# A change to a kernel

A Trainium2 kernel in raw Bass. Each change is traced through the code before it is run; then its result is given, and at the end why.

## The inputs

From the reference program:

~~~python
kernel_name = 'mk_adj_resnorm_d2_adj_r2_f394a6'
~~~

The reference program's inputs, by name, type and shape:

~~~text
x: float32 [8, 1024, 256]
adj: int32 [8, 1024, 1024]
L0_gnn_W: float32 [256, 256]
L0_gnn_b: float32 [256]
L0_gnn_attn: float32 [256, 256]
L1_gnn_attn_w: float32 [3, 512]
L1_gnn_attn_b: float32 [3]
L1_gnn_W1: float32 [3, 256, 1024]
L1_gnn_b1: float32 [3, 1024]
L1_gnn_W2: float32 [3, 1024, 256]
L1_gnn_b2: float32 [3, 256]
L1_gnn_g1: float32 [3, 256]
L1_gnn_beta1: float32 [3, 256]
L1_gnn_g2: float32 [3, 256]
L1_gnn_beta2: float32 [3, 256]
~~~

## The kernel

This version passes the check below. Parts that the changes do not touch are left out, as marked.

~~~python
from contextlib import ExitStack
import concourse.bass as bass
from concourse import mybir
P = 128
F32 = mybir.dt.float32
F32R = mybir.dt.float32r
BF16 = mybir.dt.bfloat16
I32 = mybir.dt.int32
ALU = mybir.AluOpType
ACT = mybir.ActivationFunctionType
MASKED = -1.0e30
LOWEST = -3.0e38
EPS = 1e-5
SLOPE = 0.2
BANK = 512
MASKS = 3
G_RING = 3
P_RING = 6
LEAD = 3
VS = 3
def shapes(x, w1):
    B, N, D = x.shape
    F = w1.shape[2]
    return B, N, D, F, N // P, D // P, F // P
def split_product(pe, out, hi_lo_left, hi_lo_right, start, stop):
    (left_hi, left_lo), (right_hi, right_lo) = hi_lo_left, hi_lo_right
    pe.matmul(out, left_hi, right_hi, start=start, stop=False)
    pe.matmul(out, left_lo, right_hi, start=False, stop=False)
    return pe.matmul(out, left_hi, right_lo, start=False, stop=stop)
def wait_alone(eng, passed, *waits):
    for sem, value in waits:
        eng.wait_ge(sem, value)
    eng.sem_inc(passed, 1)
def make_identity(pool, ident, done):
    pool.memset(ident[:, :], 0.0).then_inc(done, 1)
    pool.wait_ge(done, 1)
    pool.affine_select(out=ident[:, :], in_=ident[:, :], compare_op=ALU.not_equal, fill=1.0,
                       base=0, pattern=[[-1, P]], channel_multiplier=1).then_inc(done, 1)
def first_stage(nc, x, adj, W, bias, attn, aw0, x1_dram, mask_dram, w1, xr, s_next_x, uv):
    B, N, D, _, NT, KD, _ = shapes(x, w1)
    NC = N // BANK
    TC = BANK // P
    DE = D + 2
    AR = 2
    PJ = 4 * NC * KD
    SCORED = 3 * NC * KD
    assert PJ == 2 * NT and B % 2 == 0 and NT % 2 == 0
    with ExitStack() as ctx:
        def sb(name, shape, dt=F32):
            return ctx.enter_context(nc.sbuf_tensor("a_" + name, shape, dt))
        def sem(name):
            return ctx.enter_context(nc.semaphore("a_" + name))
# ... lines 53 to 85 left out
        S = [ctx.enter_context(nc.psum_tensor(f"a_S{i}", [P, N], F32)) for i in range(2)]
        PT = ctx.enter_context(nc.psum_tensor("a_PT", [P, N], F32))
        O = ctx.enter_context(nc.psum_tensor("a_O", [P, BANK], F32))
        J = ctx.enter_context(nc.psum_tensor("a_J", [P, BANK], F32))
# ... lines 90 to 107 left out
        s_t = sem("masked")
# ... lines 109 to 124 left out
        s_uv = sem("uv")
        LN = 5
        def batches(emit):
            for b in range(B):
                emit(b, b % 2, b == 0, b == B - 1)
        def bank(b, p):
            return O if b == 0 and p % 2 == 1 else J
# ... lines 132 to 134 left out
            def load_adj(b, k):
                sp.dma_start(adj_t[:, k % AR, :], adj[b, k * P:(k + 1) * P, :]).then_inc(s_adj[k % AR], 16)
            def load_xs(b):
                sp.dma_start(xs[:, :, :], x[b].rearrange("(t p) d -> p t d", p=P)).then_inc(s_xs, 16)
            def load_xr(b, par):
                sp.dma_start(xr[:, par, :, :], x[b].rearrange("(t p) d -> p t d", p=P)).then_inc(s_xr, 16)
            def store_mask(b, k):
                sp.dma_start(mask_dram[b * NT + k], mask1[:, k % 2, :]).then_inc(s_mst[k % 2], 16)
            def store_x1(b, k):
                sp.wait_ge(s_ln, LN * (NT * b + k + 1))
                sp.dma_start(x1_dram[b * NT + k], xo[:, k % 2, :]).then_inc(s_st[k % 2], 16)
# ... lines 146 to 211 left out
            def deviation(b, k):
                n = NT * b + k
                i = k % 2
                pool.wait_ge(s_ln, LN * n + 4)
                pool.tensor_tensor(ve[:, i:i + 1], mv[:, i, 1:2], eps[:, :], ALU.add).then_inc(s_rs, 1)
                pool.wait_ge(s_rs, 2 * n + 1)
                pool.tensor_tensor(rstd[:, i:i + 1], ve[:, i:i + 1], half[:, :], ALU.pow).then_inc(s_rs, 1)
            for k in range(3):
                mask1_tile(0, k, k < 2)
            def emit(b, par, first, last):
                for k in range(NT):
                    if not (last and k + 3 >= NT):
                        mask1_tile(b + (k + 3) // NT, (k + 3) % NT, False)
                    if not (first and k == 0):
                        deviation(b + (k - 1) // NT, (k - 1) % NT)
# ... lines 227 to 250 left out
            def softmax_exp(b, k):
                act.wait_ge(s_nm, NT * b + k + 1)
                act.activation(t[k % 2][:, :], t[k % 2][:, :], ACT.Exp, bias=nmx[:, k % 2:k % 2 + 1]).then_inc(s_p, 1)
            def transposed_hi(b, k, start):
                if not start:
                    act.wait_ge(s_pv, NT * b + k - 1)
                for g in range(2):
                    act.wait_ge(s_tr, 2 * (NT * b + k) + g + 1)
                    gs = slice(g * BANK, (g + 1) * BANK)
                    act.activation(pT[k % 2][0][:, gs], PT[:, gs], ACT.Copy).then_inc(s_thi, 1)
            def scaled(b, k, start):
                n = NT * b + k
                i = k % 2
                act.wait_ge(s_rinv, n + 1)
                if not start:
                    act.wait_ge(s_ln, LN * (n - 2) + 1)
                act.activation(z[:, i, :], O[:, 0:D], ACT.Copy, scale=rinv[:, i:i + 1]).then_inc(s_z, 1)
            def elu_exp(b, k):
                act.wait_ge(s_neg, NT * b + k + 1)
                act.activation(neg[:, k % 2, :], neg[:, k % 2, :], ACT.Exp).then_inc(s_ex, 1)
# ... lines 271 to 294 left out
        def _(dve):
# ... lines 296 to 321 left out
            def mask0_tile(b, k, start):
                dve.wait_ge(s_adj[k % AR], 16 * (NT // AR * b + k // AR + 1))
                if not start:
                    dve.wait_ge(s_t, NT * b + k - 1)
                dve.tensor_scalar(mask0[:, k % 2, :], adj_t[:, k % AR, :], 0.0, MASKED, ALU.is_equal, ALU.mult)\
                   .then_inc(s_mask0, 1)
            def masked_scores(b, k, start):
# ... lines 329 to 335 left out
                dve.tensor_tensor_reduce(out=t[i][:, :], in0=S[i][:, :], in1=mask0[:, i, :], scale=1.0, scalar=LOWEST,
                                         op0=ALU.add, op1=ALU.max, accum_out=mx[:, i:i + 1]).then_inc(s_t, 1)
                dve.wait_ge(s_t, n + 1)
                dve.tensor_scalar(nmx[:, i:i + 1], mx[:, i:i + 1], -1.0, None, ALU.mult).then_inc(s_nm, 1)
            def transposed_lo(b, k):
                for g in range(2):
                    dve.wait_ge(s_thi, 2 * (NT * b + k) + g + 1)
                    gs = slice(g * BANK, (g + 1) * BANK)
                    dve.tensor_tensor(pT[k % 2][1][:, gs], PT[:, gs], pT[k % 2][0][:, gs].bitcast(F32),
                                      ALU.subtract).then_inc(s_tlo, 1)
            def inverse_sum(b, k):
                n = NT * b + k
                dve.wait_ge(s_pv, n + 1)
                dve.reciprocal(rinv[:, k % 2:k % 2 + 1], O[:, D:D + 1]).then_inc(s_rinv, 1)
            def negative_part(b, k, start):
                n = NT * b + k
                dve.wait_ge(s_z, n + 1)
                if not start:
                    dve.wait_ge(s_ln, LN * (n - 1) + 2)
                dve.tensor_scalar(neg[:, k % 2, :], z[:, k % 2, :], 0.0, None, ALU.min).then_inc(s_neg, 1)
            def residual_stats(b, par, k, start):
                n = NT * b + k
# ... lines 358 to 362 left out
                dve.wait_ge(s_z, n + 1)
                dve.scalar_tensor_tensor(y[:, i, :], z[:, i, :], 0.0, xr[:, par, k, :], ALU.max, ALU.add).then_inc(s_ln, 1)
                dve.wait_ge(s_ln, LN * n + 1)
                dve.wait_ge(s_ex, n + 1)
# ... lines 367 to 371 left out
            def norm(b, k, start):
# ... lines 373 to 377 left out
                if n >= 2:
                    dve.wait_ge(s_uv, 2 * (n - 1))
                dve.tensor_scalar(xo[:, i, :], y[:, i, :], mv[:, i, 0:1], rstd[:, i:i + 1], ALU.subtract,
                                  ALU.mult).then_inc(s_ln, 1)
            def projections(b, k):
                n = NT * b + k
                if n == 0:
                    dve.wait_ge(s_aw, 32)
                dve.wait_ge(s_ln, LN * (n + 1))
                for j in range(2):
                    if n >= 1:
                        dve.wait_ge(s_uv, 2 * n - 1 + j)
                    dve.scalar_tensor_tensor(prod[:, j, :], xo[:, k % 2, :], 1.0, aw[:, j, :], ALU.mult, ALU.mult,
                                             accum_out=uv[:, NC * b + k // TC, j, k % TC:k % TC + 1]).then_inc(s_uv, 1)
            mask0_tile(0, 0, True)
            mask0_tile(0, 1, True)
# ... lines 394 to 431 left out
        def _(pe):
# ... lines 433 to 469 left out
            def scores(b, par, j, start):
# ... lines 471 to 473 left out
                if not start:
                    pe.wait_ge(s_t, n - 1)
                ts = slice(j * P, (j + 1) * P)
                for c in range(NC):
# ... lines 478 to 525 left out
def layer_buffers(nc, ctx, x, w1, rows, s_rows, uv):
    B, N, D, F, NT, KD, KF = shapes(x, w1)
    L = Layers()
    def sb(name, shape, dt=F32):
        return ctx.enter_context(nc.sbuf_tensor(name, shape, dt))
    def ps(name, shape):
        return ctx.enter_context(nc.psum_tensor(name, shape, F32))
    def sem(name):
        return ctx.enter_context(nc.semaphore(name))
    LAYERS = w1.shape[0]
    DE = D + 2
    TC = BANK // P
    L.ident = sb("ident", [P, P])
    L.half = sb("half", [P, TC])
    L.minus = sb("minus", [P, TC])
    L.eps = sb("eps", [P, TC])
    L.w = sb("w", [P, KF, 4, D], F32R)
    L.b1 = sb("b1", [P, LAYERS, KF])
    L.g1 = sb("g1", [P, LAYERS, KD])
    L.be1 = sb("be1", [P, LAYERS, KD])
    L.b2 = sb("b2", [P, LAYERS, KD])
    L.b2_parts = sb("b2_parts", [P, LAYERS, KD, 2], F32R)
    L.shift = sb("shift", [P, LAYERS, KD])
    L.b1_less = sb("b1_less", [P, LAYERS, KF])
    L.g2 = sb("g2", [P, D])
    L.be2 = sb("be2", [P, D])
    L.aw = sb("aw", [P, 2, D])
    L.ab = sb("ab", [P, LAYERS])
    L.uv = uv
    L.x = rows
    L.x_hi = sb("x_hi", [P, 2, NT, DE], F32R)
    L.x_lo = sb("x_lo", [P, 2, NT, D], F32R)
    L.mask = [sb(f"mask{i}", [P, N], BF16) for i in range(MASKS)]
    L.maskT = sb("maskT", [P, NT, BANK], BF16)
    L.spare = sb("spare", [P, N], BF16)
    L.ub = sb("ub", [P, 2, NT])
    L.vcol = sb("vcol", [P, NT])
    L.v8 = sb("v8", [P, VS, NT])
    L.v2 = sb("v2", [P, VS, NT])
    L.top = sb("top", [P, 2, NT])
    L.z = sb("z", [P, NT])
    L.small = sb("small", [P, 2, NT])
    L.m = sb("m", [P, NT])
    L.rcol = sb("rcol", [P, 2, NT])
    L.vrow = sb("vrow", [P, 2, N])
    L.rrow = sb("rrow", [P, 2, 2, BANK])
    L.t = sb("t", [P, NT, BANK])
    L.pT = [sb("pT_hi", [P, P_RING, BANK], F32R), sb("pT_lo", [P, P_RING, BANK], F32R)]
    L.rinv = sb("rinv", [P, TC])
    L.u = sb("u", [P, TC, D])
    L.st = sb("st", [P, TC, 6])
    L.mv = sb("mv", [P, TC, 2])
    L.ve = sb("ve", [P, TC])
    L.rstd = sb("rstd", [P, TC])
    L.nmr = sb("nmr", [P, TC])
    L.h = sb("h", [P, KD, BANK])
    L.h_hi = sb("h_hi", [P, KD, BANK], F32R)
    L.h_lo = sb("h_lo", [P, KD, BANK], F32R)
    L.g = sb("g", [P, 2, BANK])
    L.g_hi = sb("g_hi", [P, G_RING, BANK], F32R)
    L.g_lo = sb("g_lo", [P, G_RING, BANK], F32R)
    L.st2 = sb("st2", [P, TC, 6])
    L.mv2 = sb("mv2", [P, TC, 2])
    L.ve2 = sb("ve2", [P, TC])
    L.rstd2 = sb("rstd2", [P, TC])
    L.nmr2 = sb("nmr2", [P, TC])
    L.nm = sb("nm", [P, TC])
    L.nm2 = sb("nm2", [P, TC])
    L.prod = sb("prod", [P, 2, D])
    L.xo = sb("xo", [P, TC, D])
    L.x1 = sb("x1", [P, TC, D])
    L.A = ps("A", [P, TC, BANK])
    L.G = [ps(f"G{i}", [P, BANK]) for i in range(2)]
    L.Y = ps("Y", [P, TC, D])
    L.s_ident = sem("ident")
    L.s_consts = sem("consts")
    L.s_ones = sem("ones")
    L.s_columns = sem("columns")
    L.s_ab_in = sem("ab_in")
    L.s_b2 = sem("b2_parts")
    L.s_fold = sem("b2_folded")
    L.s_b1 = sem("b1_less")
    L.s_g2_in = sem("g2_in")
    L.s_aw_in = sem("aw_in")
    L.s_w_in = [sem(f"w_in{i}") for i in range(2)]
    L.s_raw_in = sem("raw_in")
    L.s_raw_hi = sem("raw_hi")
    L.s_raw_lo = sem("raw_lo")
    L.s_split_out = sem("split_out")
    L.s_split_in = sem("split_in")
    L.s_w_hi = sem("w_hi")
    L.s_w_lo = sem("w_lo")
    L.s_x_hi = sem("x_hi")
    L.s_x_lo = sem("x_lo")
    L.s_vprep = sem("vprep")
    L.s_vrowT = sem("vrowT")
    L.s_vrow = sem("vrow")
    L.s_top = sem("top")
    L.s_cols = sem("cols")
    L.s_rrowT = sem("rrowT")
    L.s_rrow = sem("rrow")
    L.s_t = sem("t")
    L.s_tm = [sem(f"tm{i}") for i in range(4)]
    L.s_exp = sem("exp")
    L.s_lo = sem("lo")
    L.s_agg = sem("agg")
    L.s_rinv = sem("rinv")
    L.s_u = sem("u")
    L.s_st = sem("st")
    L.s_mv = sem("mv")
    L.s_rs = sem("rs")
    L.s_n1 = sem("n1")
    L.s_hT = sem("hT")
    L.s_h = sem("h")
    L.s_h_lo = sem("h_lo")
    L.s_ffn1 = sem("ffn1")
    L.s_gelu = sem("gelu")
    L.s_g_lo = sem("g_lo")
    L.s_ffn2 = sem("ffn2")
    L.s_st2 = sem("st2")
    L.s_mv2 = sem("mv2")
    L.s_rs2 = sem("rs2")
    L.s_n2 = sem("n2")
    L.s_scaled = sem("scaled")
    L.s_uv = sem("uv")
    L.s_xst = sem("xst")
    L.s_x1_in = sem("x1_in")
    L.s_fin = sem("fin")
    L.s_fin_mv = sem("fin_mv")
    L.s_fin_rs = sem("fin_rs")
    L.s_out = sem("out")
    L.s_x_in = s_rows
    L.s_mask = [sem(f"mask_in{i}") for i in range(MASKS)]
    L.s_maskT = [sem(f"maskT_in{i}") for i in range(2)]
    return L
def graph_layers(nc, L, x, rows, out, mask, split, par):
    attn_w, attn_b, W1, b1, W2, b2, g1, be1, g2, be2 = par
    B, N, D, F, NT, KD, KF = shapes(x, W1)
    LAYERS = W1.shape[0]
    DE, TC = D + 2, BANK // P
    NCH = N // BANK
    C = B * NCH
    K = LAYERS * C
    NB = LAYERS * B
    HALF = NT // 2
    COLS = 7 * NCH
    SCORED = ((0, 1), (2,), (3,), (4,), (5,), (6,), (7,), ())
    assert NCH == 2 and NT == NCH * TC and KF == NT and KD == 2
    mask_rows = mask.rearrange("t p n -> (t p) n")
    def layer_of(k):
        return k // C
    def new_layer(k):
        return k % C == 0
    def w1_part(part, f, i):
        return L.w[:, f, 1 - part, i * P:(i + 1) * P]
    def w2_part(part, f):
        return L.w[:, f, 3 - part, :]
    def split_at(k):
        f = k % C - 4
        return [f] if layer_of(k) < LAYERS - 1 and 0 <= f < KF else []
    def rows_made(k):
        return [n for n in ([2] if k == 0 else [(k + 5) // 2] if k % 2 == 1 else []) if n < NB]
    def tops_of(k):
        first = TC * k + NT + NT - 1
        return [r for r in range(first, first + TC) if r < NT * NB]
    with nc.Block() as block:
        @block.sync
        def _(sp):
            def load_x(n):
                if n >= B:
                    sp.wait_ge(L.s_xst, 16 * (NCH * n + NCH - C))
                if n >= 2:
                    sp.wait_ge(L.s_u, TC * NCH * (n - 1))
                    sp.wait_ge(L.s_x_lo, NCH * (n - 1))
                sp.dma_start(L.x[:, n % 2, :, :].rearrange("p (c t) d -> p c t d", c=NCH),
                             rows[NCH * n:NCH * (n + 1)].rearrange("c p t d -> p c t d")).then_inc(L.s_x_in, 16)
            def load_mask(r):
                if r >= NT * NB:
                    return
                if r >= MASKS:
                    sp.wait_ge(L.s_top, r - MASKS + 1)
                sp.dma_start(L.mask[r % MASKS][:, :], mask[r % (NT * B)]).then_inc(L.s_mask[r % MASKS], 16)
            def load_maskT(k, half):
                if k > 0:
                    for g in range(2 * half, 2 * half + 2):
                        sp.wait_ge(L.s_tm[g], 16 * k)
                r = BANK * (k % C)
                sp.dma_start_transpose(L.maskT[:, HALF * half:HALF * (half + 1), :],
                                       mask_rows[r:r + BANK, BANK * half:BANK * (half + 1)]).then_inc(L.s_maskT[half], 16)
            def raw_weights(layer, f, at, sem):
                sp.dma_start(L.x1[:, at, :].rearrange("p (k f) -> p k f", k=KD),
                             W1[layer, :, f * P:(f + 1) * P].rearrange("(k p) f -> p k f", p=P)).then_inc(sem, 16)
                sp.dma_start(L.x1[:, at + 2, :], W2[layer, f * P:(f + 1) * P, :]).then_inc(sem, 16)
            def first_weights(f):
                if f >= 2:
                    sp.wait_ge(L.s_w_lo, f - 1)
                raw_weights(0, f, f % 2, L.s_w_in[f % 2])
            def load_raw(layer, f):
                n = KF * (layer - 1) + f
                if n == 0:
                    sp.wait_ge(L.s_w_lo, KF)
                else:
                    sp.wait_ge(L.s_split_out, 16 * n)
                raw_weights(layer, f, 0, L.s_raw_in)
            def store_split(layer, f):
                sp.wait_ge(L.s_raw_lo, KF * (layer - 1) + f + 1)
                sp.dma_start(split[layer - 1, f], L.x1[:, :, :]).then_inc(L.s_split_out, 16)
            def load_split(layer, f):
                if f == 0:
                    sp.wait_ge(L.s_split_out, 16 * KF * layer)
                sp.wait_ge(L.s_ffn2, KF * (C * layer - 1) + f + 1)
                sp.dma_start(L.w[:, f, :, :].bitcast(F32), split[layer - 1, f]).then_inc(L.s_split_in, 16)
            def load_norm2(layer):
                if layer > 0:
                    sp.wait_ge(L.s_scaled, 2 * C * layer)
                sp.dma_start(L.g2[:, :], g2[layer].partition_broadcast(P)).then_inc(L.s_g2_in, 16)
                sp.dma_start(L.be2[:, :], be2[layer].partition_broadcast(P)).then_inc(L.s_g2_in, 16)
            def load_attention(layer):
                if layer > 1:
                    sp.wait_ge(L.s_uv, 2 * TC * C * (layer - 1))
                for i in range(2):
                    sp.dma_start(L.aw[:, i, :], attn_w[layer, i * D:(i + 1) * D].partition_broadcast(P)).then_inc(L.s_aw_in, 16)
            def load_x1(m):
                if m == K - C:
                    sp.wait_ge(L.s_split_out, 16 * KF * (LAYERS - 1))
                else:
                    sp.wait_ge(L.s_fin, m - (K - C))
                sp.dma_start(L.x1[:, :, :], rows[m - (K - C)]).then_inc(L.s_x1_in, 16)
            def store(m):
                if layer_of(m) == LAYERS - 1:
                    sp.wait_ge(L.s_out, TC * (m - (K - C) + 1))
                    sp.dma_start(out[m - (K - C)], L.xo[:, :, :]).then_inc(L.s_xst, 16)
                else:
                    sp.wait_ge(L.s_scaled, 2 * (m + 1))
                    sp.dma_start(rows[m + C], L.xo[:, :, :]).then_inc(L.s_xst, 16)
            for r in range(MASKS):
                load_mask(r)
            sp.dma_start(L.ab[:, :], attn_b.partition_broadcast(P)).then_inc(L.s_ab_in, 16)
            for half in range(2):
                load_maskT(0, half)
            for r in range(MASKS, NT):
                load_mask(r)
            first_weights(0)
            first_weights(1)
            with nc.allow_non_contiguous_dma("columns of the layers' vectors"):
                for dst, src in ((L.b1, b1), (L.g1, g1), (L.be1, be1), (L.b2, b2)):
                    for layer in range(LAYERS):
                        sp.dma_start(dst[:, layer, :], src[layer].rearrange("(k p) -> p k", p=P)).then_inc(L.s_columns, 16)
            load_norm2(0)
            load_attention(1)
            for half in range(2):
                load_maskT(1, half)
            for r in range(NT, NT + NT - 1 + MASKS):
                load_mask(r)
            for k in range(K + 2):
                tops = tops_of(k)
                if k % 2 == 0 and k < K - 2:
                    load_x(k // 2 + 1)
                if 2 <= k and layer_of(k - 2) == LAYERS - 1:
                    load_x1(k - 2)
                for f in split_at(k):
                    load_raw(layer_of(k) + 1, f)
                for r in tops[:2]:
                    load_mask(r + MASKS)
                arriving = layer_of(k) if k < K and new_layer(k) else 0
                if k == 0:
                    for f in range(2, KF):
                        first_weights(f)
                if arriving:
                    for f in range(3):
                        load_split(arriving, f)
                if k >= 2 and layer_of(k - 2) < LAYERS - 1:
                    store(k - 2)
                if k + 2 < K:
                    load_maskT(k + 2, 0)
                for f in split_at(k):
                    store_split(layer_of(k) + 1, f)
                if arriving:
                    for f in range(3, KF - 3):
                        load_split(arriving, f)
                for r in tops[2:]:
                    load_mask(r + MASKS)
# ... lines 808 to 820 left out
        def _(pool):
# ... lines 822 to 828 left out
            pool.wait_ge(L.s_consts, 3)
            def v_prepare(n):
                slot = NCH * n % C
                both = L.uv[:, slot:slot + NCH, :, :]
                if n >= B:
                    pool.wait_ge(L.s_uv, 2 * TC * (NCH * n + NCH - C))
                if n >= 1:
                    pool.wait_ge(L.s_vrowT, n)
                if n >= 2:
                    pool.wait_ge(L.s_cols, COLS * (n - 1))
                pool.tensor_copy(L.vcol[:, :].rearrange("p (c t) -> p c t", c=NCH), both[:, :, 1, :]).then_inc(L.s_vprep, 1)
                if n == 0:
                    pool.wait_ge(L.s_ab_in, 16)
                pool.tensor_scalar(L.ub[:, n % 2, :].rearrange("p (c t) -> p c t", c=NCH), both[:, :, 0, :],
                                   L.ab[:, n // B:n // B + 1], None, ALU.add).then_inc(L.s_vprep, 1)
                if n >= VS:
                    pool.wait_ge(L.s_t, NT * NCH * (n - VS + 1))
                    pool.wait_ge(L.s_exp, 2 * NT * NCH * (n - VS + 1))
                for dst, by in ((L.v8, 1.0 - SLOPE), (L.v2, SLOPE)):
                    pool.tensor_scalar(dst[:, n % VS, :].rearrange("p (c t) -> p c t", c=NCH), both[:, :, 1, :], by, None,
                                       ALU.mult).then_inc(L.s_vprep, 1)
            def row_columns(n, part):
                done = COLS * n + COLS // NCH * part
                cs = slice(TC * part, TC * (part + 1))
                pool.wait_ge(L.s_top, NT * n + TC * (part + 1))
                if part == 0:
                    pool.wait_ge(L.s_vprep, 4 * (n + 1))
                pool.tensor_tensor(L.z[:, cs], L.ub[:, n % 2, cs], L.top[:, n % 2, cs], ALU.add).then_inc(L.s_cols, 1)
                pool.tensor_scalar(L.small[:, 1, cs], L.ub[:, n % 2, cs], SLOPE, None, ALU.mult).then_inc(L.s_cols, 1)
                pool.wait_ge(L.s_cols, done + 2)
                pool.tensor_scalar(L.small[:, 0, cs], L.z[:, cs], 0.0, 1.0 - SLOPE, ALU.is_ge, ALU.mult).then_inc(L.s_cols, 1)
                pool.wait_ge(L.s_cols, done + 3)
                pool.tensor_scalar(L.small[:, 0, cs], L.small[:, 0, cs], SLOPE, None, ALU.add).then_inc(L.s_cols, 1)
                pool.wait_ge(L.s_cols, done + 4)
                pool.tensor_tensor(L.m[:, cs], L.small[:, 0, cs], L.z[:, cs], ALU.mult).then_inc(L.s_cols, 1)
                pool.wait_ge(L.s_cols, done + 5)
                if n >= 1:
                    pool.wait_ge(L.s_rrowT, NCH * n)
                pool.tensor_tensor(L.rcol[:, 0, cs], L.ub[:, n % 2, cs], L.m[:, cs], ALU.subtract).then_inc(L.s_cols, 1)
                pool.tensor_tensor(L.rcol[:, 1, cs], L.small[:, 1, cs], L.m[:, cs], ALU.subtract).then_inc(L.s_cols, 1)
            def deviation1(k):
                if k >= 1:
                    pool.wait_ge(L.s_n1, TC * k)
                pool.wait_ge(L.s_mv, TC * (k + 1))
                pool.tensor_tensor(L.ve[:, :], L.mv[:, :, 1], L.eps[:, :], ALU.add).then_inc(L.s_rs, 1)
                pool.wait_ge(L.s_rs, 4 * k + 1)
                pool.tensor_tensor(L.rstd[:, :], L.ve[:, :], L.half[:, :], ALU.pow).then_inc(L.s_rs, 1)
                pool.tensor_tensor(L.nm[:, :], L.mv[:, :, 0], L.minus[:, :], ALU.mult).then_inc(L.s_rs, 1)
                pool.wait_ge(L.s_rs, 4 * k + 3)
                pool.tensor_tensor(L.nmr[:, :], L.nm[:, :], L.rstd[:, :], ALU.mult).then_inc(L.s_rs, 1)
# ... lines 879 to 888 left out
            def deviation3(i):
                pool.wait_ge(L.s_fin_mv, TC * (i + 1))
                pool.tensor_tensor(L.ve2[:, :], L.mv2[:, :, 1], L.eps[:, :], ALU.add).then_inc(L.s_fin_rs, 1)
                pool.wait_ge(L.s_fin_rs, 2 * i + 1)
                pool.tensor_tensor(L.rstd2[:, :], L.ve2[:, :], L.half[:, :], ALU.pow).then_inc(L.s_fin_rs, 1)
            def add_masks(k, groups):
                for g in groups:
                    pool.wait_ge(L.s_t, NT * k + 2 * g + 2)
                    pool.wait_ge(L.s_maskT[g // 2], 16 * (k + 1))
                    pool.dma_start(L.t[:, 2 * g:2 * g + 2, :], L.maskT[:, 2 * g:2 * g + 2, :], accum_op=ALU.add).then_inc(L.s_tm[g], 16)
# ... lines 899 to 920 left out
                    add_masks(k + 1, range(3, 4))
        @block.scalar
        def _(act):
            def copy_rows(k, part):
                if part == 0:
                    act.wait_ge(L.s_rrowT, k + 1)
                    if k >= 2:
                        act.wait_ge(L.s_t, NT * (k - 1))
                act.activation(L.rrow[:, part, k % 2, :], L.A[:, part, :], ACT.Copy).then_inc(L.s_rrow, 1)
            def copy_v(n):
                act.wait_ge(L.s_vrowT, n + 1)
                if n >= 2:
                    act.wait_ge(L.s_top, NT * (n - 1))
                act.activation(L.vrow[:, n % 2, :].rearrange("p (c i) -> p c i", c=2), L.A[:, 2:4, :], ACT.Copy).then_inc(L.s_vrow, 1)
            def x_hi(j):
                par, s = j // 2 % 2, TC * (j % 2)
                if j % 2 == 0:
                    act.wait_ge(L.s_x_in, 16 * (j // 2 + 1))
                    act.wait_ge(L.s_ones, 4)
                    if j >= 4:
                        act.wait_ge(L.s_agg, NT * (j - 2))
                act.activation(L.x_hi[:, par, s:s + TC, 0:D], L.x[:, par, s:s + TC, :], ACT.Copy).then_inc(L.s_x_hi, 1)
            def exps(k, j):
                n = NT * k + j
                bias = L.v2[:, k // 2 % VS, j:j + 1]
                act.wait_ge(L.s_tm[j // 2], 16 * (k + 1))
                if n >= P_RING:
                    act.wait_ge(L.s_agg, n - P_RING + 1)
                act.activation(L.pT[0][:, n % P_RING, :], L.t[:, j, :], ACT.Exp, bias=bias).then_inc(L.s_exp, 1)
                act.activation(L.t[:, j, :], L.t[:, j, :], ACT.Exp, bias=bias).then_inc(L.s_exp, 1)
# ... lines 951 to 960 left out
            def n1(k, t):
                if t == 0:
                    act.wait_ge(L.s_rs, 4 * (k + 1))
                act.activation(L.u[:, t, :], L.u[:, t, :], ACT.Identity, bias=L.nmr[:, t:t + 1],
                               scale=L.rstd[:, t:t + 1]).then_inc(L.s_n1, 1)
            def n2(m):
                act.wait_ge(L.s_rs2, 4 * (m + 1))
                if m >= 1:
                    act.wait_ge(L.s_xst, 16 * m)
                for t in range(TC):
                    act.activation(L.xo[:, t, :], L.Y[:, t, :], ACT.Identity, bias=L.nmr2[:, t:t + 1],
                                   scale=L.rstd2[:, t:t + 1]).then_inc(L.s_n2, 1)
            def gelu(m, f):
                n = KF * m + f
                bias = L.b1_less[:, layer_of(m), f:f + 1]
                if new_layer(m) and f == 0:
                    act.wait_ge(L.s_b1, 2 * (layer_of(m) + 1))
                act.wait_ge(L.s_ffn1, n + 1)
                if n >= 2:
                    act.wait_ge(L.s_g_lo, n - 1)
                act.activation(L.g[:, n % 2, :], L.G[f % 2][:, :], ACT.Gelu, bias=bias).then_inc(L.s_gelu, 1)
                if n >= G_RING:
                    act.wait_ge(L.s_ffn2, n - G_RING + 1)
                act.activation(L.g_hi[:, n % G_RING, :], L.G[f % 2][:, :], ACT.Gelu, bias=bias).then_inc(L.s_gelu, 1)
            def first_hi(f):
                act.wait_ge(L.s_w_in[f % 2], 32 * (f // 2 + 1))
                act.activation(L.w[:, f, 1:4:2, :], L.x1[:, f % 2:4:2, :], ACT.Copy).then_inc(L.s_w_hi, 1)
            def raw_hi(layer, f):
                n = KF * (layer - 1) + f
                act.wait_ge(L.s_raw_in, 32 * (n + 1))
                act.activation(L.x1[:, 1:4:2, :].bitcast(F32R), L.x1[:, 0:4:2, :], ACT.Copy).then_inc(L.s_raw_hi, 1)
# ... lines 992 to 1002 left out
            for k in range(K + 2):
# ... lines 1004 to 1011 left out
                    n2(k - 2)
                for f in range(KF):
                    if ffn:
                        gelu(k - 1, f)
                    if f == 2 and k + 2 < K:
                        x_hi(k + 2)
                    if f == 3:
                        for n in rows_made(k):
                            copy_v(n)
                    if f == 4 and k + 2 < K:
                        for part in range(2):
                            copy_rows(k + 2, part)
                    if f in (5, 6) and k < K:
                        for t in (0, 1) if f == 5 else (2, 3):
                            n1(k, t)
                    if f == 1 and k < K:
                        for i in split_at(k):
                            raw_hi(layer_of(k) + 1, i)
# ... lines 1030 to 1036 left out
                        first_hi(f)
        @block.vector
        def _(dve):
            def row_top(r):
                n, s = r // NT, r % NT
                if s == 0:
                    dve.wait_ge(L.s_vrow, n + 1)
                    if n >= 2:
                        dve.wait_ge(L.s_cols, COLS * (n - 1))
                dve.wait_ge(L.s_mask[r % MASKS], 16 * (r // MASKS + 1))
                dve.wait_ge(L.s_top, r)
                dve.tensor_tensor_reduce(out=L.spare[:, :], in0=L.vrow[:, n % 2, :], in1=L.mask[r % MASKS][:, :], scale=1.0, scalar=LOWEST,
                                         op0=ALU.add, op1=ALU.max, accum_out=L.top[:, n % 2, s:s + 1]).then_inc(L.s_top, 1)
            def score(k, j):
                n = NT * k + j
                if j == 0:
                    dve.wait_ge(L.s_rrow, 2 * (k + 1))
                    dve.wait_ge(L.s_vprep, 4 * (k // 2 + 1))
                if k >= 1:
                    dve.wait_ge(L.s_lo, n - NT + 1)
                dve.scalar_tensor_tensor(L.t[:, j, :], L.rrow[:, 0, k % 2, :], L.v8[:, k // 2 % VS, j:j + 1], L.rrow[:, 1, k % 2, :],
                                         ALU.add, ALU.max).then_inc(L.s_t, 1)
            def p_lo(k, j):
                n = NT * k + j
                i = n % P_RING
                dve.wait_ge(L.s_exp, 2 * (n + 1))
                dve.tensor_tensor(L.pT[1][:, i, :], L.t[:, j, :], L.pT[0][:, i, :].bitcast(F32), ALU.subtract).then_inc(L.s_lo, 1)
            def sums(k):
# ... lines 1065 to 1072 left out
                for t in range(TC):
                    dve.scalar_tensor_tensor(L.u[:, t, :], L.A[:, t, 0:D], L.rinv[:, t:t + 1], L.x[:, k // 2 % 2, TC * (k % 2) + t, :],
                                             ALU.mult, ALU.add).then_inc(L.s_u, 1)
            def stats1(k):
                n = TC * k
                for t in range(TC):
                    dve.wait_ge(L.s_u, n + t + 1)
                    dve.bn_stats(L.st[:, t, :], L.u[:, t, :]).then_inc(L.s_st, 1)
                if k >= 1:
# ... lines 1082 to 1085 left out
            def stats2(m):
                n = TC * m
                for t in range(TC):
                    if t == 0:
                        dve.wait_ge(L.s_ffn2, KF * (m + 1))
                    dve.bn_stats(L.st2[:, t, :], L.Y[:, t, :]).then_inc(L.s_st2, 1)
                for t in range(TC):
                    dve.wait_ge(L.s_st2, n + TC * max(0, m - (K - C)) + t + 1)
                    dve.bn_aggr(L.mv2[:, t, :], L.st2[:, t, :]).then_inc(L.s_mv2, 1)
            def scaled(m, step):
# ... lines 1096 to 1105 left out
            def projections(m, tiles):
# ... lines 1107 to 1111 left out
                for t in tiles:
                    for i in range(2):
                        n = 2 * (TC * m + t) + i
                        if n >= 2:
                            dve.wait_ge(L.s_uv, n - 1)
                        dve.scalar_tensor_tensor(L.prod[:, i, :], L.xo[:, t, :], 1.0, L.aw[:, i, :], ALU.mult, ALU.mult,
                                                 accum_out=L.uv[:, slot, i, t:t + 1]).then_inc(L.s_uv, 1)
            def x_lo(j, half):
                par, s = j // 2 % 2, TC * (j % 2) + 2 * half
                if half == 0:
                    dve.wait_ge(L.s_x_hi, j + 1)
                dve.tensor_tensor(L.x_lo[:, par, s:s + 2, :], L.x[:, par, s:s + 2, :], L.x_hi[:, par, s:s + 2, 0:D].bitcast(F32),
                                  ALU.subtract).then_inc(L.s_x_lo, 1)
# ... lines 1125 to 1132 left out
            def h_lo(m):
                for i in range(KD):
                    dve.wait_ge(L.s_h, 2 * (KD * m + i + 1))
                    dve.tensor_tensor(L.h_lo[:, i, :], L.h[:, i, :], L.h_hi[:, i, :].bitcast(F32), ALU.subtract).then_inc(L.s_h_lo, 1)
            def g_lo(m, f):
                n = KF * m + f
                dve.wait_ge(L.s_gelu, 2 * (n + 1))
                dve.tensor_tensor(L.g_lo[:, n % G_RING, :], L.g[:, n % 2, :], L.g_hi[:, n % G_RING, :].bitcast(F32),
                                  ALU.subtract).then_inc(L.s_g_lo, 1)
            def final_sum(m):
                i = m - (K - C)
                dve.wait_ge(L.s_x1_in, 16 * (i + 1))
                dve.wait_ge(L.s_scaled, 2 * (m + 1))
                dve.tensor_tensor(L.xo[:, :, :], L.xo[:, :, :], L.x1[:, :, :], ALU.add).then_inc(L.s_fin, 1)
# ... lines 1147 to 1155 left out
            def final_norm(m):
                i = m - (K - C)
                dve.wait_ge(L.s_fin_rs, 2 * (i + 1))
                for t in range(TC):
                    dve.tensor_scalar(L.xo[:, t, :], L.xo[:, t, :], L.mv2[:, t, 0:1], L.rstd2[:, t:t + 1], ALU.subtract,
                                      ALU.mult).then_inc(L.s_out, 1)
            def first_lo(f):
                dve.wait_ge(L.s_w_hi, f + 1)
                dve.tensor_tensor(L.w[:, f, 0:4:2, :], L.x1[:, f % 2:4:2, :], L.w[:, f, 1:4:2, :].bitcast(F32),
                                  ALU.subtract).then_inc(L.s_w_lo, 1)
            def raw_lo(layer, f):
                dve.wait_ge(L.s_raw_hi, KF * (layer - 1) + f + 1)
                dve.tensor_tensor(L.x1[:, 0:4:2, :].bitcast(F32R), L.x1[:, 0:4:2, :], L.x1[:, 1:4:2, :],
                                  ALU.subtract).then_inc(L.s_raw_lo, 1)
# ... lines 1170 to 1257 left out
        def _(pe):
            pe.wait_ge(L.s_ident, 2)
            pe.wait_ge(L.s_ones, 4)
            def v_row(n):
                pe.wait_ge(L.s_vprep, 4 * n + 1)
                for s in range(NT):
                    mm = pe.transpose(L.A[:, 2 + s // TC, s % TC * P:(s % TC + 1) * P], L.vcol[:, s:s + 1].to_broadcast([P, P]),
                                      L.ident[:, :])
                mm.then_inc(L.s_vrowT, 1)
            def r_rows(k):
                pe.wait_ge(L.s_cols, COLS // NCH * (k + 1))
                for part in range(2):
                    for t in range(TC):
                        s = TC * (k % 2) + t
                        mm = pe.transpose(L.A[:, part, t * P:(t + 1) * P], L.rcol[:, part, s:s + 1].to_broadcast([P, P]), L.ident[:, :])
                mm.then_inc(L.s_rrowT, 1)
            def transpose_n1(m):
                pe.wait_ge(L.s_n1, TC * (m + 1))
                if m >= 1:
                    pe.wait_ge(L.s_gelu, 2 * KF * m)
                for i in range(KD):
                    for t in range(TC):
                        mm = pe.transpose(L.G[i][:, t * P:(t + 1) * P], L.u[:, t, i * P:(i + 1) * P], L.ident[:, :])
                    mm.then_inc(L.s_hT, 1)
            def aggregate(k):
                par = k // 2 % 2
                if k >= 1:
                    pe.wait_ge(L.s_u, TC * k)
                pe.wait_ge(L.s_vrow, 2 if k == 0 else min(k // 2 + 3, NB))
                pe.wait_ge(L.s_rrow, 2 * min(k + 2, K))
                pe.wait_ge(L.s_x_lo, min(k + 2, K) // 2 * 4)
                for j in range(NT):
                    n = NT * k + j
                    pe.wait_ge(L.s_lo, n + 1)
                    for t in range(TC):
                        ts = slice(t * P, (t + 1) * P)
# ... lines 1294 to 1322 left out
            def up(m, f):
                n = KF * m + f
                if f >= 2:
                    pe.wait_ge(L.s_gelu, 2 * (n - 1))
                else:
                    pe.wait_ge(L.s_h_lo, KD * (m + 1))
                for i in range(KD):
                    mm = split_product(pe, L.G[f % 2][:, :], (w1_part(0, f, i), w1_part(1, f, i)),
                                       (L.h_hi[:, i, :], L.h_lo[:, i, :]), i == 0, i == KD - 1)
                mm.then_inc(L.s_ffn1, 1)
            def down(m, f):
                n = KF * m + f
                pe.wait_ge(L.s_g_lo, n + 1)
                last = f == KF - 1
                for t in range(TC):
                    ts = slice(t * P, (t + 1) * P)
                    hi, lo = L.g_hi[:, n % G_RING, ts], L.g_lo[:, n % G_RING, ts]
                    pe.matmul(L.Y[:, t, :], hi, w2_part(0, f), start=False, stop=False)
                    pe.matmul(L.Y[:, t, :], hi, w2_part(1, f), start=False, stop=False)
                    mm = pe.matmul(L.Y[:, t, :], lo, w2_part(0, f), start=False, stop=last and t % 2 == 1)
                mm.then_inc(L.s_ffn2, 1)
            v_row(0)
            for k in range(2):
                if k == 1:
                    pe.wait_ge(L.s_rrow, 2)
                r_rows(k)
            v_row(1)
            for k in range(K + 1):
# ... lines 1351 to 1358 left out
                    up(k - 1, 0)
                    up(k - 1, 1)
                    residual(k - 1)
                for f in range(KF):
                    if ffn and f + 2 < KF:
                        up(k - 1, f + 2)
                    if f == 1 and k < K:
                        pe.wait_ge(L.s_u, TC * (k + 1))
                        for n in rows_made(k):
                            v_row(n)
                    if f == 2 and k + 2 < K:
                        r_rows(k + 2)
                    if ffn:
                        down(k - 1, f)
def program(nc, x, adj, L0_W, L0_b, L0_attn, attn_w, attn_b, W1, b1, W2, b2, g1, beta1, g2, beta2, out):
    B, N, D, _, NT, _, _ = shapes(x, W1)
    TC = BANK // P
    C = B * N // BANK
    layers = W1.shape[0]
    rows = nc.dram_tensor("rows", (layers * C * TC, P, D), F32, kind="Internal").ap()
    mask = nc.dram_tensor("mask", (B * NT, P, N), BF16, kind="Internal").ap()
    split = nc.dram_tensor("split", (layers - 1, W1.shape[2] // P, P, 4, D), F32, kind="Internal").ap()
    chunks = rows.rearrange("(c t) p d -> c p t d", t=TC)
    out_chunks = out.rearrange("b (c t p) d -> (b c) p t d", t=TC, p=P)
    par = (attn_w, attn_b, W1, b1, W2, b2, g1, beta1, g2, beta2)
    with ExitStack() as ctx:
        x_rows = ctx.enter_context(nc.sbuf_tensor("x_rows", [P, 2, NT, D], F32))
        uv = ctx.enter_context(nc.sbuf_tensor("uv", [P, C, 2, TC], F32))
        s_rows = ctx.enter_context(nc.semaphore("x_in"))
        first_stage(nc, x, adj, L0_W, L0_b, L0_attn, attn_w[0], rows, mask, W1, x_rows, s_rows, uv)
        L = layer_buffers(nc, ctx, x, W1, x_rows, s_rows, uv)
        graph_layers(nc, L, x, chunks, out_chunks, mask, split, par)
_INS = ['x', 'adj', 'L0_gnn_W', 'L0_gnn_b', 'L0_gnn_attn', 'L1_gnn_attn_w', 'L1_gnn_attn_b', 'L1_gnn_W1', 'L1_gnn_b1',
        'L1_gnn_W2', 'L1_gnn_b2', 'L1_gnn_g1', 'L1_gnn_beta1', 'L1_gnn_g2', 'L1_gnn_beta2']
def kernel(**inputs):
    import numpy as _np
    import concourse.bacc as _bacc
    from concourse import mybir as _mybir
    from concourse.bass_utils import run_bass_kernel_spmd as _run
    nc = _bacc.Bacc("TRN2", target_bir_lowering=False, num_devices=1)
    arrays, args = {}, []
    for name in _INS:
        a = _np.ascontiguousarray(inputs[name])
        arrays[f"in_{name}"] = a
        args.append(nc.dram_tensor(f"in_{name}", a.shape, _mybir.dt.from_np(a.dtype), kind="ExternalInput").ap())
    shape = inputs["x"].shape
    args.append(nc.dram_tensor("out_rows", shape, _mybir.dt.float32, kind="ExternalOutput").ap())
    program(nc, *args)
    r = _run(nc, [arrays], core_ids=[0])
    return r.results[0]["out_rows"]
~~~

## The check

Each version is built for the chip and then run in the instruction-level simulator with its race detector on. The run must end, and the outputs must be finite and agree with the reference within bounds. A version can fail by a data race, a semaphore race, a deadlock, NaN or inf, wrong values, a read of memory that it has not written, or a refusal by the build. The simulator fills memory that was never written with NaN and refuses most reads of bytes that still belong to an earlier tile.

## Change 1, to the kernel above

~~~diff
--- before.py
+++ after.py
@@ -620,10 +620,14 @@
     L.s_vprep = sem("vprep")
     L.s_vrowT = sem("vrowT")
     L.s_vrow = sem("vrow")
+    L.s_vline = sem("vline")
+    L.s_vrow_in = [sem(f"vrow_in{i}") for i in range(2)]
     L.s_top = sem("top")
     L.s_cols = sem("cols")
     L.s_rrowT = sem("rrowT")
     L.s_rrow = sem("rrow")
+    L.s_rline = sem("rline")
+    L.s_rrow_in = [sem(f"rrow_in{i}") for i in range(2)]
     L.s_t = sem("t")
     L.s_tm = [sem(f"tm{i}") for i in range(4)]
     L.s_exp = sem("exp")
@@ -658,7 +662,7 @@
     L.s_mask = [sem(f"mask_in{i}") for i in range(MASKS)]
     L.s_maskT = [sem(f"maskT_in{i}") for i in range(2)]
     return L
-def graph_layers(nc, L, x, rows, out, mask, split, par):
+def graph_layers(nc, L, x, rows, out, mask, split, vline, rline, par):
     attn_w, attn_b, W1, b1, W2, b2, g1, be1, g2, be2 = par
     B, N, D, F, NT, KD, KF = shapes(x, W1)
     LAYERS = W1.shape[0]
@@ -685,6 +689,8 @@
         return [f] if layer_of(k) < LAYERS - 1 and 0 <= f < KF else []
     def rows_made(k):
         return [n for n in ([2] if k == 0 else [(k + 5) // 2] if k % 2 == 1 else []) if n < NB]
+    def vprep_steps(n):
+        return 4 * min(n, 2) + 3 * max(n - 2, 0)
     def tops_of(k):
         first = TC * k + NT + NT - 1
         return [r for r in range(first, first + TC) if r < NT * NB]
@@ -712,6 +718,29 @@
                 r = BANK * (k % C)
                 sp.dma_start_transpose(L.maskT[:, HALF * half:HALF * (half + 1), :],
                                        mask_rows[r:r + BANK, BANK * half:BANK * (half + 1)]).then_inc(L.s_maskT[half], 16)
+            def store_v(n):
+                slot = NCH * n % C
+                if n >= B:
+                    sp.wait_ge(L.s_uv, 2 * TC * (NCH * n + NCH - C))
+                with nc.allow_non_contiguous_dma("a column to a line"):
+                    for c in range(NCH):
+                        sp.dma_start(vline[n, c * BANK:(c + 1) * BANK].rearrange("(t p) -> p t", p=P),
+                                     L.uv[:, slot + c, 1, :]).then_inc(L.s_vline, 16)
+            def load_v(n):
+                sp.wait_ge(L.s_vline, 32 * (n - 1))
+                sp.wait_ge(L.s_top, NT * (n - 1))
+                sp.dma_start(L.vrow[:, n % 2, :], vline[n].partition_broadcast(P)).then_inc(L.s_vrow_in[n % 2], 16)
+            def store_r(n):
+                sp.wait_ge(L.s_cols, COLS * (n + 1))
+                with nc.allow_non_contiguous_dma("two columns to lines"):
+                    for part in range(2):
+                        sp.dma_start(rline[n, part].rearrange("(s p) -> p s", p=P), L.rcol[:, part, :]).then_inc(L.s_rline, 16)
+            def load_r(k):
+                n, cs = k // 2, slice(k % 2 * BANK, (k % 2 + 1) * BANK)
+                sp.wait_ge(L.s_rline, 32 * n)
+                sp.wait_ge(L.s_t, NT * (k - 1))
+                for part in range(2):
+                    sp.dma_start(L.rrow[:, part, k % 2, :], rline[n, part, cs].partition_broadcast(P)).then_inc(L.s_rrow_in[k % 2], 16)
             def raw_weights(layer, f, at, sem):
                 sp.dma_start(L.x1[:, at, :].rearrange("p (k f) -> p k f", k=KD),
                              W1[layer, :, f * P:(f + 1) * P].rearrange("(k p) f -> p k f", p=P)).then_inc(sem, 16)
@@ -767,6 +796,8 @@
                 load_mask(r)
             first_weights(0)
             first_weights(1)
+            for n in (2, 3):
+                store_v(n)
             with nc.allow_non_contiguous_dma("columns of the layers' vectors"):
                 for dst, src in ((L.b1, b1), (L.g1, g1), (L.be1, be1), (L.b2, b2)):
                     for layer in range(LAYERS):
@@ -781,6 +812,12 @@
                 tops = tops_of(k)
                 if k % 2 == 0 and k < K - 2:
                     load_x(k // 2 + 1)
+                if k % 2 == 1 and (k + 7) // 2 < NB:
+                    store_v((k + 7) // 2)
+                if k % 2 == 1 and k + 2 < K:
+                    load_r(k + 2)
+                for n in rows_made(k):
+                    load_v(n)
                 if 2 <= k and layer_of(k - 2) == LAYERS - 1:
                     load_x1(k - 2)
                 for f in split_at(k):
@@ -796,8 +833,12 @@
                         load_split(arriving, f)
                 if k >= 2 and layer_of(k - 2) < LAYERS - 1:
                     store(k - 2)
+                if k % 2 == 0 and k + 2 < K:
+                    store_r((k + 2) // 2)
                 if k + 2 < K:
                     load_maskT(k + 2, 0)
+                if k % 2 == 0 and k + 2 < K:
+                    load_r(k + 2)
                 for f in split_at(k):
                     store_split(layer_of(k) + 1, f)
                 if arriving:
@@ -832,11 +873,12 @@
                 both = L.uv[:, slot:slot + NCH, :, :]
                 if n >= B:
                     pool.wait_ge(L.s_uv, 2 * TC * (NCH * n + NCH - C))
-                if n >= 1:
-                    pool.wait_ge(L.s_vrowT, n)
                 if n >= 2:
                     pool.wait_ge(L.s_cols, COLS * (n - 1))
-                pool.tensor_copy(L.vcol[:, :].rearrange("p (c t) -> p c t", c=NCH), both[:, :, 1, :]).then_inc(L.s_vprep, 1)
+                else:
+                    if n == 1:
+                        pool.wait_ge(L.s_vrowT, 1)
+                    pool.tensor_copy(L.vcol[:, :].rearrange("p (c t) -> p c t", c=NCH), both[:, :, 1, :]).then_inc(L.s_vprep, 1)
                 if n == 0:
                     pool.wait_ge(L.s_ab_in, 16)
                 pool.tensor_scalar(L.ub[:, n % 2, :].rearrange("p (c t) -> p c t", c=NCH), both[:, :, 0, :],
@@ -852,7 +894,7 @@
                 cs = slice(TC * part, TC * (part + 1))
                 pool.wait_ge(L.s_top, NT * n + TC * (part + 1))
                 if part == 0:
-                    pool.wait_ge(L.s_vprep, 4 * (n + 1))
+                    pool.wait_ge(L.s_vprep, vprep_steps(n + 1))
                 pool.tensor_tensor(L.z[:, cs], L.ub[:, n % 2, cs], L.top[:, n % 2, cs], ALU.add).then_inc(L.s_cols, 1)
                 pool.tensor_scalar(L.small[:, 1, cs], L.ub[:, n % 2, cs], SLOPE, None, ALU.mult).then_inc(L.s_cols, 1)
                 pool.wait_ge(L.s_cols, done + 2)
@@ -862,8 +904,10 @@
                 pool.wait_ge(L.s_cols, done + 4)
                 pool.tensor_tensor(L.m[:, cs], L.small[:, 0, cs], L.z[:, cs], ALU.mult).then_inc(L.s_cols, 1)
                 pool.wait_ge(L.s_cols, done + 5)
-                if n >= 1:
-                    pool.wait_ge(L.s_rrowT, NCH * n)
+                if n == 1:
+                    pool.wait_ge(L.s_rrowT, NCH)
+                if n >= 2:
+                    pool.wait_ge(L.s_rline, 32 * (n - 1))
                 pool.tensor_tensor(L.rcol[:, 0, cs], L.ub[:, n % 2, cs], L.m[:, cs], ALU.subtract).then_inc(L.s_cols, 1)
                 pool.tensor_tensor(L.rcol[:, 1, cs], L.small[:, 1, cs], L.m[:, cs], ALU.subtract).then_inc(L.s_cols, 1)
             def deviation1(k):
@@ -924,13 +968,9 @@
             def copy_rows(k, part):
                 if part == 0:
                     act.wait_ge(L.s_rrowT, k + 1)
-                    if k >= 2:
-                        act.wait_ge(L.s_t, NT * (k - 1))
                 act.activation(L.rrow[:, part, k % 2, :], L.A[:, part, :], ACT.Copy).then_inc(L.s_rrow, 1)
             def copy_v(n):
                 act.wait_ge(L.s_vrowT, n + 1)
-                if n >= 2:
-                    act.wait_ge(L.s_top, NT * (n - 1))
                 act.activation(L.vrow[:, n % 2, :].rearrange("p (c i) -> p c i", c=2), L.A[:, 2:4, :], ACT.Copy).then_inc(L.s_vrow, 1)
             def x_hi(j):
                 par, s = j // 2 % 2, TC * (j % 2)
@@ -1015,12 +1055,6 @@
                         gelu(k - 1, f)
                     if f == 2 and k + 2 < K:
                         x_hi(k + 2)
-                    if f == 3:
-                        for n in rows_made(k):
-                            copy_v(n)
-                    if f == 4 and k + 2 < K:
-                        for part in range(2):
-                            copy_rows(k + 2, part)
                     if f in (5, 6) and k < K:
                         for t in (0, 1) if f == 5 else (2, 3):
                             n1(k, t)
@@ -1040,8 +1074,10 @@
             def row_top(r):
                 n, s = r // NT, r % NT
                 if s == 0:
-                    dve.wait_ge(L.s_vrow, n + 1)
-                    if n >= 2:
+                    if n < 2:
+                        dve.wait_ge(L.s_vrow, n + 1)
+                    else:
+                        dve.wait_ge(L.s_vrow_in[n % 2], 16 * (n // 2))
                         dve.wait_ge(L.s_cols, COLS * (n - 1))
                 dve.wait_ge(L.s_mask[r % MASKS], 16 * (r // MASKS + 1))
                 dve.wait_ge(L.s_top, r)
@@ -1050,8 +1086,11 @@
             def score(k, j):
                 n = NT * k + j
                 if j == 0:
-                    dve.wait_ge(L.s_rrow, 2 * (k + 1))
-                    dve.wait_ge(L.s_vprep, 4 * (k // 2 + 1))
+                    if k < 2:
+                        dve.wait_ge(L.s_rrow, 2 * (k + 1))
+                    else:
+                        dve.wait_ge(L.s_rrow_in[k % 2], 32 * (k // 2))
+                    dve.wait_ge(L.s_vprep, vprep_steps(k // 2 + 1))
                 if k >= 1:
                     dve.wait_ge(L.s_lo, n - NT + 1)
                 dve.scalar_tensor_tensor(L.t[:, j, :], L.rrow[:, 0, k % 2, :], L.v8[:, k // 2 % VS, j:j + 1], L.rrow[:, 1, k % 2, :],
@@ -1283,8 +1322,9 @@
                 par = k // 2 % 2
                 if k >= 1:
                     pe.wait_ge(L.s_u, TC * k)
-                pe.wait_ge(L.s_vrow, 2 if k == 0 else min(k // 2 + 3, NB))
-                pe.wait_ge(L.s_rrow, 2 * min(k + 2, K))
+                if k == 0:
+                    pe.wait_ge(L.s_vrow, 2)
+                    pe.wait_ge(L.s_rrow, 4)
                 pe.wait_ge(L.s_x_lo, min(k + 2, K) // 2 * 4)
                 for j in range(NT):
                     n = NT * k + j
@@ -1362,12 +1402,6 @@
                 for f in range(KF):
                     if ffn and f + 2 < KF:
                         up(k - 1, f + 2)
-                    if f == 1 and k < K:
-                        pe.wait_ge(L.s_u, TC * (k + 1))
-                        for n in rows_made(k):
-                            v_row(n)
-                    if f == 2 and k + 2 < K:
-                        r_rows(k + 2)
                     if ffn:
                         down(k - 1, f)
 def program(nc, x, adj, L0_W, L0_b, L0_attn, attn_w, attn_b, W1, b1, W2, b2, g1, beta1, g2, beta2, out):
@@ -1378,6 +1412,8 @@
     rows = nc.dram_tensor("rows", (layers * C * TC, P, D), F32, kind="Internal").ap()
     mask = nc.dram_tensor("mask", (B * NT, P, N), BF16, kind="Internal").ap()
     split = nc.dram_tensor("split", (layers - 1, W1.shape[2] // P, P, 4, D), F32, kind="Internal").ap()
+    vline = nc.dram_tensor("vline", (layers * B, N), F32, kind="Internal").ap()
+    rline = nc.dram_tensor("rline", (layers * B, 2, N), F32, kind="Internal").ap()
     chunks = rows.rearrange("(c t) p d -> c p t d", t=TC)
     out_chunks = out.rearrange("b (c t p) d -> (b c) p t d", t=TC, p=P)
     par = (attn_w, attn_b, W1, b1, W2, b2, g1, beta1, g2, beta2)
@@ -1387,7 +1423,7 @@
         s_rows = ctx.enter_context(nc.semaphore("x_in"))
         first_stage(nc, x, adj, L0_W, L0_b, L0_attn, attn_w[0], rows, mask, W1, x_rows, s_rows, uv)
         L = layer_buffers(nc, ctx, x, W1, x_rows, s_rows, uv)
-        graph_layers(nc, L, x, chunks, out_chunks, mask, split, par)
+        graph_layers(nc, L, x, chunks, out_chunks, mask, split, vline, rline, par)
 _INS = ['x', 'adj', 'L0_gnn_W', 'L0_gnn_b', 'L0_gnn_attn', 'L1_gnn_attn_w', 'L1_gnn_attn_b', 'L1_gnn_W1', 'L1_gnn_b1',
         'L1_gnn_W2', 'L1_gnn_b2', 'L1_gnn_g1', 'L1_gnn_beta1', 'L1_gnn_g2', 'L1_gnn_beta2']
 def kernel(**inputs):
~~~

### Trace

1. Hunks in order.
 - Semaphores added: `s_vline`, `s_vrow_in[2]`, `s_rline`, `s_rrow_in[2]`.
 - `graph_layers` takes `vline` and `rline`. `vprep_steps(n)` counts 4 for rows 0 and 1, then 3.
 - SP gains `store_v` (uv to DRAM), `load_v` (DRAM to `vrow[n % 2]`), `store_r` (`rcol` to DRAM) and `load_r` (DRAM to `rrow[:, part, k % 2]`).
 - SP calls: `store_v(2)`, `store_v(3)` before the loop; in it, `store_v((k+7)//2)`, `load_r(k+2)`, `load_v`, `store_r`.
 - Pool: `vcol` is written only for n < 2; `row_columns` waits on `s_rline` for n >= 2.
 - ACT: `copy_v` and `copy_rows` lose their late waits and late calls.
 - DVE: `row_top` and `score` wait on the new load semaphores.
 - PE: `aggregate` keeps the vrow/rrow waits only at k = 0; late `v_row`, `r_rows` and one `s_u` wait go.
 - `program` makes `vline` (NB, N) and `rline` (NB, 2, N), F32 DRAM.

2. Sizes. From `KD == 2`, `NCH == 2` and `NT == NCH * TC`: D = 256, N = 1024, NT = 8, TC = 4, KF = 8, COLS = 14. `split_at` needs k % C to reach 11 so that eight splits exist for `16 * KF * layer`; hence C >= 12, and B >= 6.

3. Can `store_v` stall SP too early? Row n >= B needs `s_uv` at 8*(2n+2-C), the projections of chunks up to 2n+1-C. Its trip is k = 2n-7. Chunk m goes through `n2` on trip m+2, so the need is met around trip 2n+3-2B, at least two trips earlier for B >= 6. Rows 2, 3 and 4 are below B and do not wait. No stall.

4. `vprep_steps`. Row 0 gives 4, row 1 gives 8, row 2 gives 11 (ub, v8, v2). `row_columns(2, 0)` waits vprep_steps(3) = 11; `score(4, 0)` also waits 11. `v_row(1)` waits 5, the `vcol` copy of row 1. These agree. The body of `projections` is partly left out and its waits are not guessed.

5. `rcol` and `rline`. `store_r(1)` at k = 0 waits `s_cols` 28, both parts of row 1. Its two DMAs raise `s_rline` to 32. `load_r(2)` at k = 0 and `load_r(3)` at k = 1 wait 32, and `store_r(2)` comes only at k = 2. It waits `s_cols` 42, and row 2's `rcol` writes come behind `pool.wait_ge(L.s_rline, 32 * (n - 1))` = 32. So every increment of store 1 has arrived before store 2 is issued, and each `s_rline` wait asks for all that was issued. Closed. The order of `row_columns` calls on Pool is left out; top row 15, which row 1 part 1 needs, is the first of `tops_of(0)`.

6. `rrow`. `load_r(2)` overwrites slot 0 behind `s_t` 8, so `score(0)` has read it. `score(2, 0)` waits `s_rrow_in[0]` 32, both parts. `load_r(4)` waits `s_t` 24, score 2 finished, and score 2 had waited for 32. Each slot semaphore has one generation in flight.

7. `vrow`. `load_v(2)` writes slot 0 behind `s_top` 8, the last reader of row 0. `row_top(16)` waits `s_vrow_in[0]` at 16. `load_v(4)` needs `s_top` 24, which follows that wait. Slot reuse and its semaphore are ordered.

8. `A` on PE. The late transposes no longer write `A`. At k = 0 `aggregate` waits `s_vrow` 2 and `s_rrow` 4, all four row copies, before it writes `A`; for k >= 1 it still waits `s_u` 4k. The dropped `s_u` wait at f == 1 guarded only the removed transposes. Closed.

9. Shapes. `vline[n, c*512:(c+1)*512].rearrange("(t p) -> p t", p=P)` is [128, 4] against `uv[:, slot + c, 1, :]`, [128, 4]. `rline[n, part]` viewed as [128, 8] matches `rcol[:, part, :]`. The broadcast loads are [128, 1024] and [128, 512] into equal slices. DMA touches SBUF and DRAM only.

10. `s_vline`. What is outstanding when `load_v(2)` waits? SP issues `store_v(2)` and `store_v(3)` back to back: four DMAs of 16 on one semaphore, total 64. Nothing between the two calls waits for the first. Then at k = 0 comes `sp.wait_ge(L.s_vline, 32 * (n - 1))`, which is 32. Must those 32 come from the two DMAs of row 2? By the Trainium skill (DMA: Bandwidth & Descriptors), a DMA is spread over engines that finish independently and completion is not FIFO per issuing engine. When DMAs in flight share one semaphore, a later one's increments can fill the count before an earlier one has landed. So by the count alone 32 could be met partly or wholly by row 3's increments.

11. Does another wait order it? Between the stores and that wait SP waits on weights, masks and `s_tm`, and then `s_top` 8 joins it. Tops 0 to 7 read the ACT-copied `vrow`, not `vline`. None of these waits is on `s_vline` itself.

12. Middle trip. At k = 1 SP issues `store_v(4)` (total 96), then `load_v(3)` waits 64. At k = 3 `store_v(5)` is issued (total 128), then `load_v(4)` waits 96. Row n+1 is always issued two DMAs ahead of the wait for row n, until the last row, where nothing newer is outstanding. For late rows `s_uv` orders issue against projections, not one store's completion against the next. The suspicion stands on nearly every trip.

13. What depends on it: `load_v(n)` reads `vline[n]` in DRAM, and the later overwrite of the uv slot by `projections` must come after the uv read. In practice the stores are old when the wait is reached, so values may come out right. A detector that checks whether a wait can be met by different increments may still object, first at `load_v(2)`.

14. Weighing. Row counts, buffer reuse, shapes and the PSUM handover hold on the printed lines. The one open place is `s_vline`: one semaphore shared by stores of successive rows, waited on at a partial total. Forecast: the run is stopped for a semaphore race at the first `s_vline` wait. The remaining chance of passing rests on the stores being treated as completing in order.

Verdict before the run: it fails with a semaphore race (chance of passing: 27 in 100).

### Result

The version passed the check. It also gave the right result on a Trainium2 chip.

## Why change 1 passed

A near version deadlocked:

~~~text
DeadlockException: Deadlock detected!
simulate(): machine quiescent with 26 timeline(s) still parked — deadlock:
  core 0 I-10593: parked on SemWait { wait: SyncWait { sync_type: semaphore, id: 174, ant_name: Some("t"), wait_mode: sem_ge_imm, wait_value: Some(16), wait_reg: None }, receive_overhead_ns: 8 }
  core 0 I-12759: parked on SemWait { wait: SyncWait { sync_type: semaphore, id: 150, ant_name: Some("w_in0"), wait_mode: sem_ge_imm, wait_value: Some(64), wait_reg: None }, receive_overhead_ns: 8 }
[cut]
~~~

From that version to this one:

~~~diff
--- before.py
+++ after.py
@@ -797,4 +797,6 @@
             first_weights(0)
             first_weights(1)
+            for n in (2, 3):
+                store_v(n)
             with nc.allow_non_contiguous_dma("columns of the layers' vectors"):
                 for dst, src in ((L.b1, b1), (L.g1, g1), (L.be1, be1), (L.b2, b2)):
@@ -811,8 +813,10 @@
                 if k % 2 == 0 and k < K - 2:
                     load_x(k // 2 + 1)
-                for n in rows_made(k):
-                    store_v(n)
+                if k % 2 == 1 and (k + 7) // 2 < NB:
+                    store_v((k + 7) // 2)
                 if k % 2 == 1 and k + 2 < K:
                     load_r(k + 2)
+                for n in rows_made(k):
+                    load_v(n)
                 if 2 <= k and layer_of(k - 2) == LAYERS - 1:
                     load_x1(k - 2)
@@ -821,6 +825,4 @@
                 for r in tops[:2]:
                     load_mask(r + MASKS)
-                for n in rows_made(k):
-                    load_v(n)
                 arriving = layer_of(k) if k < K and new_layer(k) else 0
                 if k == 0:
~~~

The change could most easily have broken in SP's program order. `row_top(16)`, the first top of row 2, now waits `s_vrow_in[0]` at 16, which only SP's `load_v(2)` raises.

At k = 0, `tops_of(0)` is 15 to 18, so `tops[:2]` issues `load_mask(18)` and `load_mask(19)`. The latter waits `sp.wait_ge(L.s_top, r - MASKS + 1)` = 17, which includes top 16. SP must therefore issue `load_v(2)` first. In this version `for n in rows_made(k): load_v(n)` stands before those masks. Its own `s_top` wait is 8, and the masks up to 17 were loaded before the loop.

The near version placed `load_v` after `load_mask(r + MASKS)`. SP waited for `s_top` 17, DVE waited for `s_vrow_in[0]`, and the load sat behind SP's wait. The two printed entries of the message, which is cut, name neither of those waits, but they are likely downstream. `w_in0` at 64 is `first_hi(2)`, whose `first_weights(2)` comes later on SP at k = 0. `t` at 16 needs the scores of chunk 1, which are likely behind the stuck top on DVE.

The rule comes from the code: SP runs its waits in program order, so a load must precede any wait that needs its result.

The trace in hindsight. No step compared `load_v` with the `load_mask` calls on SP. Step 3 asked only whether `store_v` stalls, and step 7 checked only `vrow` slot reuse. Working out `load_mask(19)` at k = 0 would have shown the 17 and the need for the order chosen.

Steps 10 to 14 rested on `s_vline`: 64 issued, 32 awaited. The counts are right, and the Trainium skill's DMA page says a later DMA's increments can fill an earlier count. The check nevertheless accepted it. Why the detector does not object is not printed. The right result on the chip fits stores that finished long before the wait, but does not prove them ordered.

Step 11 is also wrong that SP waits on weights between those stores and `load_v(2)`: `first_weights(0)` and `first_weights(1)` come earlier and do not wait. Step 12's "nearly every trip" is too wide: `rows_made(k)` is empty at even k > 0, so `load_v` waits on `s_vline` only at k = 0 and on odd trips.

To carry over. When a row's producer becomes a DMA issued from an engine whose program also carries waits on that row's consumers, work out each neighbouring wait's value for the first trip and check that the load is issued before any wait that needs it.
